# Re-staged software pipeline: centring moved to ScalarE, transposed-quant eviction moved to VectorE, new step order and lags on four engines

A Trainium2 kernel in raw Bass, reviewed for correctness before it was run.

## The reference

~~~python
import numpy as np
import jax
import jax.numpy as jnp
def _softmax(x, axis=-1):
    return jax.nn.softmax(x, axis=axis)
def _gelu(x):
    return jax.nn.gelu(x, approximate=True)
def _silu(x):
    return jax.nn.silu(x)
def _sigmoid(x):
    return jax.nn.sigmoid(x)
def _layernorm(x, axis=-1, eps=1e-05):
    m = jnp.mean(x, axis=axis, keepdims=True)
    v = jnp.var(x, axis=axis, keepdims=True)
    return (x - m) / jnp.sqrt(v + eps)
def _scatter_add(tgt, idx, src, axis=0):
    return tgt.at[idx].add(src)
def _segment_sum(src, seg, n):
    return jax.ops.segment_sum(src, seg, n)
kernel_name = 'mk_xattn_ffn_d1_seqx_r4_abb50d'
def setup_inputs(seed: int=0):
    np.random.seed(seed)
    _w = jnp.asarray
    def _rec_inputs():
        import jax
        import jax.numpy as jnp
        _rk = jax.random.key(seed)
        x = -0.0003929 + 0.9999 * jax.random.normal(jax.random.fold_in(_rk, 1), (16, 112, 256), jnp.float32)
        _lenS = 112 - jax.random.randint(jax.random.fold_in(_rk, 7), (16,), 0, max(1, 112 // 4) + 1, jnp.int32)
        _lenS2 = 375 - jax.random.randint(jax.random.fold_in(_rk, 8), (16,), 0, max(1, 375 // 4) + 1, jnp.int32)
        _ctx_512P = jax.random.normal(jax.random.fold_in(_rk, 11), (16, 16, 128), jnp.float32)
        _ctx_512c = jax.random.dirichlet(jax.random.fold_in(_rk, 511), 0.3 * jnp.ones((16,), jnp.float32), (16, 375))
        _ctx_512t = jnp.einsum('bsk,bkd->bsd', _ctx_512c, _ctx_512P)
        _ctx_512t = _ctx_512t * jax.lax.rsqrt(jnp.mean(jnp.square(_ctx_512t)) + 1e-12) * 0.953939
        ctx_512 = 4.13588e-05 + 0.999923 * (_ctx_512t + 0.3 * jax.random.normal(jax.random.fold_in(_rk, 611), (16, 375, 128), jnp.float32))
        return (x, ctx_512)
    x, ctx_512 = _rec_inputs()
    def _L0_xattn_setup():
        import jax, jax.numpy as jnp
        import numpy as np
        B, LQ, LK = (8, 512, 512)
        QD, KD, VD = (256, 128, 128)
        key = jax.random.key(seed)
        ks = jax.random.split(key, 9)
        s = 0.02
        return {'query': jax.random.normal(ks[0], (B, LQ, QD), jnp.float32), 'key': jax.random.normal(ks[1], (B, LK, KD), jnp.float32), 'value': jax.random.normal(ks[2], (B, LK, VD), jnp.float32), 'Wq': jax.random.normal(ks[3], (QD, QD), jnp.float32) * s, 'bq': jnp.zeros((QD,), jnp.float32), 'Wk': jax.random.normal(ks[4], (KD, QD), jnp.float32) * s, 'bk': jnp.zeros((QD,), jnp.float32), 'Wv': jax.random.normal(ks[5], (VD, QD), jnp.float32) * s, 'bv': jnp.zeros((QD,), jnp.float32)}
    _L0_xattn_all = _L0_xattn_setup()
    _L0_xattn_in = {k: v for k, v in _L0_xattn_all.items() if k in ('Wq', 'bq', 'Wk', 'bk', 'Wv', 'bv')}
    del _L0_xattn_all
    def _L0_ffn_setup():
        import jax, jax.numpy as jnp
        import numpy as np
        FP8_MAX = 448.0
        FP8 = jnp.float8_e4m3fn
        key = jax.random.key(seed)
        kx, kw, kb = jax.random.split(key, 3)
        B, S, D_in, D_out = (4, 2048, 256, 256)
        x = jax.random.normal(kx, (B, S, D_in), dtype=jnp.float32)
        w = jax.random.normal(kw, (D_out, D_in), dtype=jnp.float32) * 0.02
        weight_scale = jnp.maximum(jnp.max(jnp.abs(w)), 1e-12) / FP8_MAX
        weight = (w / weight_scale).astype(FP8)
        bias = jax.random.normal(kb, (D_out,), dtype=jnp.float32) * 0.01
        return {'x': x, 'weight': weight, 'weight_scale': weight_scale, 'bias': bias}
    _L0_ffn_all = _L0_ffn_setup()
    _L0_ffn_in = {k: v for k, v in _L0_ffn_all.items() if k in ('weight', 'weight_scale', 'bias')}
    del _L0_ffn_all
    return {'x': x, 'ctx_512': ctx_512, 'L0_xattn_Wq': _L0_xattn_in['Wq'], 'L0_xattn_bq': _L0_xattn_in['bq'], 'L0_xattn_Wk': _L0_xattn_in['Wk'], 'L0_xattn_bk': _L0_xattn_in['bk'], 'L0_xattn_Wv': _L0_xattn_in['Wv'], 'L0_xattn_bv': _L0_xattn_in['bv'], 'L0_ffn_weight': _L0_ffn_in['weight'], 'L0_ffn_weight_scale': _L0_ffn_in['weight_scale'], 'L0_ffn_bias': _L0_ffn_in['bias']}
def reference(x, ctx_512, L0_xattn_Wq, L0_xattn_bq, L0_xattn_Wk, L0_xattn_bk, L0_xattn_Wv, L0_xattn_bv, L0_ffn_weight, L0_ffn_weight_scale, L0_ffn_bias):
    import jax
    import jax.numpy as jnp
    def _L0_xattn_ref(query, key, value, Wq, bq, Wk, bk, Wv, bv):
        import jax, jax.numpy as jnp
        import numpy as np
        B, LQ, LK = (8, 512, 512)
        QD, KD, VD = (256, 128, 128)
        q = jnp.einsum('bld,de->ble', query, Wq) + bq
        k = jnp.einsum('bld,de->ble', key, Wk) + bk
        v = jnp.einsum('bld,de->ble', value, Wv) + bv
        scores = jnp.einsum('bqe,bke->bqk', q, k)
        attn = jax.nn.softmax(scores, axis=-1)
        out = jnp.einsum('bqk,bke->bqe', attn, v)
        return out
    def _L0_ffn_ref(x, weight, weight_scale, bias):
        import jax, jax.numpy as jnp
        import numpy as np
        FP8_MAX = 448.0
        FP8 = jnp.float8_e4m3fn
        amax = jnp.max(jnp.abs(x), axis=-1, keepdims=True)
        x_scale = jnp.maximum(amax, 1e-12) / FP8_MAX
        qinput = (x / x_scale).astype(FP8)
        A = qinput.astype(x.dtype) * x_scale
        Bm = weight.astype(x.dtype) * weight_scale
        out = jnp.einsum('bsk,nk->bsn', A, Bm) + bias
        return out.astype(x.dtype)
    x = x + _L0_xattn_ref(_layernorm(x, axis=-1), ctx_512, ctx_512, L0_xattn_Wq, L0_xattn_bq, L0_xattn_Wk, L0_xattn_bk, L0_xattn_Wv, L0_xattn_bv)
    x = x + _L0_ffn_ref(_layernorm(x, axis=-1), L0_ffn_weight, L0_ffn_weight_scale, L0_ffn_bias)
    return x
_drawn_inputs = setup_inputs
def setup_inputs(seed=0):
    import zlib
    import numpy as np
    out = dict(_drawn_inputs(seed))
    spreads = {'L0_xattn_bq': (0.0, 0.377), 'L0_xattn_bk': (0.0, 0.8), 'L0_xattn_bv': (0.0, 0.1)}
    factors = {'L0_ffn_bias': 5.937}
    for name, (base, spread) in spreads.items():
        noise = np.random.default_rng([zlib.crc32(name.encode()), seed]).standard_normal(out[name].shape)
        drawn = base * np.exp(spread * noise) if base else spread * noise
        out[name] = jnp.asarray(drawn.astype(out[name].dtype))
    for name, factor in factors.items():
        out[name] = (out[name] * factor).astype(out[name].dtype)
    return out
~~~

## The kernel before

This version passed the check below.

~~~python
import concourse.bass as bass
from concourse import mybir
from contextlib import ExitStack
B, Q, DX = 16, 112, 256
K, DC = 375, 128
KP, KJ = 125, 3
PAIRS = B // 2
XC = DX // 128
FP8_MAX = 448.0
EPS = 1e-5
AMAX_FLOOR = 1e-12
CENTRE = -float(DX)
PAST = 2
GROUPS = (range(0, 1), range(1, 2), range(2, 4), range(4, 6), range(6, PAIRS))
def pairs_in(g):
    return slice(GROUPS[g].start, GROUPS[g].stop)
def groups_with(p):
    return sum(1 for pairs in GROUPS if pairs.start <= p.n)
class Pair:
    def __init__(self, half, k):
        self.half, self.k = half, k
    def back(self, pairs):
        return Pair(self.half, self.k - pairs)
    @property
    def n(self):
        return 2 * self.half + self.k
    @property
    def side(self):
        return self.k % 2
    @property
    def turn(self):
        return self.half + self.k // 2
    def exists(self):
        return not isinstance(self.half, int) or 0 <= self.n < PAIRS
def count(p, per=1, h=None, before=0):
    return 2 * per * p.half + (per * (p.k + PAST) + (per if h is None else h + 1) - before)
def xattn_ffn_kernel(nc, x, ctx, ctx_t, wq_t, wk_t, wv, bq, bv, w_t, w_scale, bias, out):
    fp32, bf16 = mybir.dt.float32, mybir.dt.bfloat16
    u8, u16, u32 = mybir.dt.uint8, mybir.dt.uint16, mybir.dt.uint32
    ALU, ACT, AX = mybir.AluOpType, mybir.ActivationFunctionType, mybir.AxisListType
    stack = ExitStack()
    with stack:
        def sb(name, shape, dt=fp32):
            return stack.enter_context(nc.sbuf_tensor(name, shape, dt))
        def ps(name, shape, dt=fp32):
            return stack.enter_context(nc.psum_tensor(name, shape, dt))
        def sem(name):
            return stack.enter_context(nc.semaphore(name))
        ident = sb("ident", [128, 128])
        ident_b = sb("ident_b", [128, 128], bf16)
        warm = sb("warm", [128, 512], bf16)
        wq_ts = sb("wq_ts", [128, XC, DX])
        wk_ts = sb("wk_ts", [128, XC, DC])
        bq_s = sb("bq_s", [128, XC])
        wqk = sb("wqk", [128, XC, DC])
        bqk = sb("bqk", [128, 1])
        wv_s = sb("wv_s", [128, DX])
        bv_b = sb("bv_b", [Q, DX])
        bias_b = sb("bias_b", [Q, DX])
        ws_s = sb("ws_s", [Q, 1])
        ws_neg = sb("ws_neg", [Q, 1])
        eps_s = sb("eps_s", [Q, 1])
        w8 = sb("w8", [128, XC, DX], u8)
        w_bits = sb("w_bits", [128, XC, DX], u16)
        w_mag = sb("w_mag", [128, XC, DX], u16)
        w_sign = sb("w_sign", [128, XC, DX], u16)
        w_sub = sb("w_sub", [128, XC, DX], bf16)
        w_abs = sb("w_abs", [128, XC, DX], bf16)
        w_b = sb("w_b", [128, XC, DX], bf16)
        x_s = sb("x_s", [Q, PAIRS, 2, DX])
        ctx_s = sb("ctx_s", [KP, PAIRS, 2, KJ, DC])
        ctx_ts = sb("ctx_ts", [DC, PAIRS, 2, K])
        stats_1 = sb("stats_1", [Q, PAIRS, 2, 6])
        moments_1 = sb("moments_1", [Q, PAIRS, 2, 2])
        log_var_1 = sb("log_var_1", [Q, PAIRS, 2])
        rstd_1 = sb("rstd_1", [Q, PAIRS, 2])
        def two(name, shape, dt=fp32):
            return [sb(f"{name}_{i}", shape, dt) for i in range(2)]
        xn = two("xn", [Q, 2, DX])
        xn_t = two("xn_t", [128, XC, 2 * Q])
        tq_t = two("tq_t", [DC, 2, Q])
        xb = two("xb", [Q, 2, DX])
        x1 = two("x1", [Q, 2, DX])
        x1b = two("x1b", [Q, 2, DX])
        sum_2 = two("sum_2", [Q, 2])
        xc = two("xc", [Q, 2, DX])
        square_sum = two("square_sum", [Q, 2])
        log_var_2 = two("log_var_2", [Q, 2])
        rstd_2 = two("rstd_2", [Q, 2])
        abs_max = two("abs_max", [Q, 2])
        q_step = two("q_step", [Q, 2])
        q_scale = two("q_scale", [Q, 2])
        out_scale = two("out_scale", [Q, 2])
        magnitude = two("magnitude", [Q, 2, DX], bf16)
        magic = two("magic", [Q, 2, DX], bf16)
        shifted = two("shifted", [Q, 2, DX])
        quant = two("quant", [Q, 2, DX], bf16)
        quant_t = two("quant_t", [128, XC, 2, Q], bf16)
        out_s = two("out_s", [Q, 2, DX])
        neg_max = sb("neg_max", [Q, 4])
        row_sum = sb("row_sum", [Q, 4])
        row_inv = sb("row_inv", [Q, 4])
        probs = two("probs", [Q, K])
        probs_t = two("probs_t", [KP, KJ, Q])
        pc_t = two("pc_t", [DC, Q])
        squares = sb("squares", [Q, DX])
        ps_x = ps("ps_x", [128, 512])
        ps_s = [ps(f"ps_s{i}", [128, 512]) for i in range(2)]
        ps_p = ps("ps_p", [128, 512])
        ps_o = [ps(f"ps_o{i}", [128, 512]) for i in range(2)]
        ps_q = ps("ps_q", [128, 1024], bf16)
        ps_f = ps("ps_f", [128, 512])
        wqk_in, wv_in, w8_in = sem("wqk_in"), sem("wv_in"), sem("w8_in")
        bv_in, bias_in, ws_in = sem("bv_in"), sem("bias_in"), sem("ws_in")
        x_in = [sem(f"x_in{i}") for i in range(len(GROUPS))]
        stats_ready, moments_ready = sem("stats_ready"), sem("moments_ready")
        log_var_1_ready, rstd_1_ready = sem("log_var_1_ready"), sem("rstd_1_ready")
        ctx_in = [sem(f"ctx_in{i}") for i in range(PAIRS)]
        ctx_t_in = [sem(f"ctx_t_in{i}") for i in range(PAIRS)]
        stored = [sem(f"stored{i}") for i in range(2)]
        ident_set, ident_ready, wqk_made, wqk_ready = sem("ident_set"), sem("ident_ready"), sem("wqk_made"), sem("wqk_ready")
        eps_ready, ws_ready, w_step = sem("eps_ready"), sem("ws_ready"), sem("w_step")
        warm_set, second_quant_ready = sem("warm_set"), sem("second_quant_ready")
        counted = {"dve": [], "act": [], "pool": [], "pe": []}
        def counting(engine, name, per=1):
            counted[engine].append((sem(name), per))
            return counted[engine][-1][0]
        def start_counts(engine, name):
            for s, per in counted[name]:
                engine.sem_inc(s, PAST * per)
        pc_ready = counting("dve", "pc_ready", 2)
        max_ready = counting("dve", "max_ready", 2)
        inv_ready = counting("dve", "inv_ready")
        x1_ready = counting("dve", "x1_ready", 2)
        abs_max_ready = counting("dve", "abs_max_ready")
        q_step_ready = counting("dve", "q_step_ready")
        q_scale_ready = counting("dve", "q_scale_ready")
        out_scale_ready = counting("dve", "out_scale_ready")
        magic_ready = counting("dve", "magic_ready")
        shifted_ready = counting("dve", "shifted_ready", 2)
        out_ready = counting("dve", "out_ready", 2)
        xt_ready = counting("act", "xt_ready")
        tq_ready = counting("act", "tq_ready")
        probs_ready = counting("act", "probs_ready", 2)
        probs_t_ready = counting("act", "probs_t_ready", 2)
        square_sum_ready = counting("act", "square_sum_ready", 2)
        log_var_2_ready = counting("act", "log_var_2_ready")
        rstd_2_ready = counting("act", "rstd_2_ready")
        magnitude_ready = counting("act", "magnitude_ready", 2)
        quant_t_ready = counting("act", "quant_t_ready")
        xn_ready = counting("pool", "xn_ready")
        xb_ready = counting("pool", "xb_ready")
        xc_ready = counting("pool", "xc_ready", 2)
        x1b_ready = counting("pool", "x1b_ready")
        quant_ready = counting("pool", "quant_ready")
        xt_made = counting("pe", "xt_made")
        tq_made = counting("pe", "tq_made")
        scores_made = counting("pe", "scores_made", 2)
        probs_t_made = counting("pe", "probs_t_made", 2)
        pc_made = counting("pe", "pc_made", 2)
        attn_made = counting("pe", "attn_made", 2)
        quant_t_made = counting("pe", "quant_t_made")
        linear_made = counting("pe", "linear_made")
        ctx_rows = ctx.rearrange("(n h) (p j) d -> n p h j d", h=2, j=KJ)
        ctx_cols = ctx_t.rearrange("(n h) d k -> n d h k", h=2)
        x_all = x.rearrange("(n h) q d -> q n h d", h=2)
        out_rows = out.rearrange("(n h) q d -> n q h d", h=2)
        KP0 = 112
        LAST_LAG = 5
        def pipeline(engine, steps):
            for u in range(PAIRS + LAST_LAG):
                steps(Pair(0, u))
        def in_step(u, n):
            return isinstance(u.half, int) and u.n == n
        def is_last(p):
            return isinstance(p.half, int) and p.n == PAIRS - 1
        def run(stage, p, *h):
            if p.exists():
                stage(p, *h)
        block = stack.enter_context(nc.Block())
        @block.sync
        def _(sp):
            def load_x(g):
                sp.dma_start(x_s[:, pairs_in(g)], x_all[:, pairs_in(g)]).then_inc(x_in[g], 16)
            def load_ctx_t(n):
                sp.dma_start(ctx_ts[:, n], ctx_cols[n]).then_inc(ctx_t_in[n], 16)
            def load_ctx(n):
                sp.dma_start(ctx_s[0:KP0, n], ctx_rows[n, 0:KP0]).then_inc(ctx_in[n], 16)
                sp.dma_start(ctx_s[KP0:KP, n], ctx_rows[n, KP0:KP]).then_inc(ctx_in[n], 16)
            def store(p):
                sp.wait_ge(out_ready, count(p, 2))
                sp.dma_start(out_rows[p.n], out_s[p.side][:]).then_inc(stored[p.side], 16)
            load_x(0)
            sp.dma_start(wk_ts[:], wk_t.rearrange("(c p) n -> p c n", p=128)).then_inc(wqk_in, 16)
            sp.dma_start(wq_ts[:], wq_t.rearrange("(c p) n -> p c n", p=128)).then_inc(wqk_in, 16)
            sp.dma_start(bq_s[:], bq).then_inc(wqk_in, 16)
            sp.dma_start(w8[:], w_t.rearrange("(c p) n -> p c n", p=128)).then_inc(w8_in, 16)
            load_ctx_t(0)
            load_x(1)
            sp.dma_start(bv_b[:], bv.rearrange("(a n) -> a n", a=1).broadcast_to([Q, DX])).then_inc(bv_in, 16)
            load_ctx(0)
            sp.dma_start(wv_s[:], wv).then_inc(wv_in, 16)
            load_ctx_t(1)
            load_x(2)
            load_ctx(1)
            sp.dma_start(bias_b[:], bias.rearrange("(a n) -> a n", a=1).broadcast_to([Q, DX])).then_inc(bias_in, 16)
            sp.dma_start(ws_s[:], w_scale.broadcast_to([Q, 1])).then_inc(ws_in, 16)
            load_ctx_t(2)
            load_ctx(2)
            load_x(3)
            load_ctx_t(3)
            load_ctx(3)
            load_x(4)
            for n in range(4, PAIRS):
                load_ctx_t(n)
                load_ctx(n)
            for n in range(PAIRS):
                store(Pair(0, n))
            for i in range(2):
                sp.wait_ge(stored[i], 16 * (1 + PAIRS // 2))
        @block.gpsimd
        def _(pool):
            def normalise_1(p):
                pool.wait_ge(moments_ready, groups_with(p))
                pool.wait_ge(rstd_1_ready, groups_with(p))
                pool.wait_ge(xt_made, count(p.back(2)))
                for h in range(2):
                    last = pool.tensor_scalar(xn[p.side][:, h], x_s[:, p.n, h], moments_1[:, p.n, h, 0:1],
                                              rstd_1[:, p.n, h:h + 1], ALU.subtract, ALU.mult)
                last.then_inc(xn_ready, 1)
            def add_bv(p):
                pool.wait_ge(bv_in, 16)
                pool.wait_ge(x_in[groups_with(p) - 1], 16)
                pool.wait_ge(x1_ready, count(p.back(2), 2))
                pool.tensor_tensor(xb[p.side][:], x_s[:, p.n], bv_b[:].unsqueeze(1).broadcast_to([Q, 2, DX]),
                                   ALU.add).then_inc(xb_ready, 1)
            def centre_2(p, h):
                pool.wait_ge(x1_ready, count(p, 2, h))
                pool.wait_ge(square_sum_ready, count(p.back(2), 2))
                pool.wait_ge(shifted_ready, count(p.back(2), 2))
                pool.tensor_scalar(xc[p.side][:, h], x1[p.side][:, h], CENTRE, sum_2[p.side][:, h:h + 1],
                                   ALU.mult, ALU.add).then_inc(xc_ready, 1)
            def add_bias(p):
                pool.wait_ge(bias_in, 16)
                pool.wait_ge(x1_ready, count(p, 2))
                pool.wait_ge(out_ready, count(p.back(2), 2))
                pool.tensor_tensor(x1b[p.side][:], x1[p.side][:], bias_b[:].unsqueeze(1).broadcast_to([Q, 2, DX]),
                                   ALU.add).then_inc(x1b_ready, 1)
            def unshift(p):
                batches = 1 if is_last(p) else 2
                pool.wait_ge(shifted_ready, count(p, 2, batches - 1))
                pool.wait_ge(quant_t_made, count(p.back(2)))
                pool.tensor_tensor(quant[p.side][:, 0:batches], shifted[p.side][:, 0:batches],
                                   magic[p.side][:, 0:batches], ALU.subtract).then_inc(quant_ready, 1)
            def steps(u):
                run(add_bv, u.back(2))
                run(normalise_1, u)
                run(centre_2, u.back(3), 0)
                run(centre_2, u.back(3), 1)
                run(add_bias, u.back(4))
                run(unshift, u.back(4))
            start_counts(pool, "pool")
            for m in (ident, ident_b):
                pool.memset(m[:], 0.0).then_inc(ident_set, 1)
            for n, m in enumerate((ident, ident_b)):
                pool.wait_ge(ident_set, n + 1)
                pool.affine_select(out=m[:], in_=m[:], compare_op=ALU.not_equal, fill=1.0, base=0,
                                   pattern=[[-1, 128]], channel_multiplier=1).then_inc(ident_ready, 1)
            pipeline(pool, steps)
        @block.scalar
        def _(act):
            def take_rstd_1(g):
                act.wait_ge(moments_ready, g + 1)
                act.activation(log_var_1[:, pairs_in(g)], moments_1[:, pairs_in(g), :, 1], ACT.Ln,
                               bias=eps_s[:, 0:1]).then_inc(log_var_1_ready, 1)
                act.wait_ge(log_var_1_ready, g + 1)
                act.activation(rstd_1[:, pairs_in(g)], log_var_1[:, pairs_in(g)], ACT.Exp,
                               scale=-0.5).then_inc(rstd_1_ready, 1)
            def evict_wqk():
                act.wait_ge(wqk_made, 1)
                act.activation(wqk[:], ps_s[0][:, 0:XC * DC], ACT.Copy).then_inc(wqk_ready, 1)
            def evict_bqk():
                act.wait_ge(wqk_made, 2)
                act.activation(bqk[:], ps_s[1][:, 0:1], ACT.Copy).then_inc(wqk_ready, 1)
            def evict_xt(p):
                act.wait_ge(xt_made, count(p))
                act.wait_ge(tq_made, count(p.back(2)))
                act.activation(xn_t[p.side][:], ps_x[:, 0:XC * 2 * Q], ACT.Copy).then_inc(xt_ready, 1)
            def evict_tq(p):
                act.wait_ge(tq_made, count(p))
                act.wait_ge(wqk_ready, 2)
                act.wait_ge(scores_made, count(p.back(2), 2))
                act.activation(tq_t[p.side][:], ps_x[:, 0:2 * Q], ACT.Identity, bias=bqk[:, 0:1]).then_inc(tq_ready, 1)
            def exp(p, h):
                slot = 2 * p.side + h
                act.wait_ge(max_ready, count(p, 2, h))
                act.wait_ge(probs_t_made, count(p.back(1), 2, h))
                act.activation(probs[h][:], ps_s[h][0:Q, 0:K], ACT.Exp, bias=neg_max[:, slot:slot + 1],
                               accum_out=row_sum[:, slot:slot + 1]).then_inc(probs_ready, 1)
            def evict_probs_t(p, h):
                act.wait_ge(probs_t_made, count(p, 2, h))
                act.wait_ge(pc_made, count(p.back(1), 2, h))
                act.activation(probs_t[h][:], ps_p[0:KP, 0:KJ * Q], ACT.Copy).then_inc(probs_t_ready, 1)
            def sum_squares(p, h):
                act.wait_ge(xc_ready, count(p, 2, h))
                act.wait_ge(square_sum_ready, count(p, 2, h, before=1))
                act.activation(squares[:], xc[p.side][:, h], ACT.Square,
                               accum_out=square_sum[p.side][:, h:h + 1]).then_inc(square_sum_ready, 1)
            def take_log_2(p):
                act.wait_ge(square_sum_ready, count(p, 2))
                act.activation(log_var_2[p.side][:], square_sum[p.side][:], ACT.Ln, bias=eps_s[:, 0:1],
                               scale=1.0 / (DX * CENTRE * CENTRE)).then_inc(log_var_2_ready, 1)
            def take_rstd_2(p):
                act.wait_ge(log_var_2_ready, count(p))
                act.wait_ge(out_scale_ready, count(p.back(2)))
                act.activation(rstd_2[p.side][:], log_var_2[p.side][:], ACT.Exp, scale=-0.5).then_inc(rstd_2_ready, 1)
            def take_magnitude(p, h):
                act.wait_ge(q_scale_ready, count(p))
                act.wait_ge(magic_ready, count(p.back(2)))
                act.activation(magnitude[p.side][:, h], xc[p.side][:, h], ACT.Abs,
                               scale=q_scale[p.side][:, h:h + 1]).then_inc(magnitude_ready, 1)
            def evict_quant_t(p):
                act.wait_ge(quant_t_made, count(p))
                act.wait_ge(linear_made, count(p.back(2)))
                act.activation(quant_t[p.side][:], ps_q[:, 0:XC * 2 * Q], ACT.Copy).then_inc(quant_t_ready, 1)
            def steps(u):
                if in_step(u, 0):
                    take_rstd_1(0)
                    evict_wqk()
                run(exp, u.back(1), 0)
                run(take_magnitude, u.back(3), 1)
                run(take_log_2, u.back(3))
                run(evict_xt, u)
                if in_step(u, 0):
                    evict_bqk()
                    take_rstd_1(1)
                run(take_rstd_2, u.back(3))
                run(evict_probs_t, u.back(1), 0)
                run(exp, u.back(1), 1)
                run(evict_tq, u)
                if in_step(u, 1):
                    take_rstd_1(2)
                if in_step(u, 3):
                    take_rstd_1(3)
                if in_step(u, 5):
                    take_rstd_1(4)
                run(evict_quant_t, u.back(4))
                run(sum_squares, u.back(2), 0)
                run(evict_probs_t, u.back(1), 1)
                run(sum_squares, u.back(2), 1)
                run(take_magnitude, u.back(2), 0)
            act.preload_act_table_set("natural_log_exp_and_others")
            start_counts(act, "act")
            act.wait_ge(eps_ready, 1)
            pipeline(act, steps)
        @block.vector
        def _(dve):
            def take_moments_1(g):
                dve.wait_ge(x_in[g], 16)
                for n in GROUPS[g]:
                    for h in range(2):
                        last = dve.bn_stats(stats_1[:, n, h], x_s[:, n, h])
                last.then_inc(stats_ready, 1)
                dve.wait_ge(stats_ready, g + 1)
                for n in GROUPS[g]:
                    for h in range(2):
                        last = dve.bn_aggr(moments_1[:, n, h], stats_1[:, n, h])
                last.then_inc(moments_ready, 1)
            def evict_pc(p, h):
                dve.wait_ge(pc_made, count(p, 2, h))
                dve.wait_ge(attn_made, count(p.back(1), 2, h))
                dve.tensor_copy(pc_t[h][:], ps_o[h][:, 0:Q]).then_inc(pc_ready, 1)
            def row_max(p, h):
                slot = 2 * p.side + h
                dve.wait_ge(scores_made, count(p, 2, h))
                dve.tensor_reduce(neg_max[:, slot:slot + 1], ps_s[h][0:Q, 0:K], AX.X, ALU.max,
                                  negate=True).then_inc(max_ready, 1)
            def invert_sums(p):
                at = slice(2 * p.side, 2 * p.side + 2)
                dve.wait_ge(probs_ready, count(p, 2))
                dve.reciprocal(row_inv[:, at], row_sum[:, at]).then_inc(inv_ready, 1)
            def residual_1(p, h):
                slot = 2 * p.side + h
                dve.wait_ge(attn_made, count(p, 2, h))
                dve.wait_ge(inv_ready, count(p))
                dve.wait_ge(xb_ready, count(p))
                dve.wait_ge(xc_ready, count(p.back(2), 2))
                dve.wait_ge(x1b_ready, count(p.back(2)))
                dve.scalar_tensor_tensor(x1[p.side][:, h], ps_o[h][0:Q, DC:DC + DX], row_inv[:, slot:slot + 1],
                                         xb[p.side][:, h], ALU.mult, ALU.add,
                                         accum_out=sum_2[p.side][:, h:h + 1]).then_inc(x1_ready, 1)
            def take_abs_max(p):
                dve.wait_ge(xc_ready, count(p, 2))
                dve.tensor_reduce(abs_max[p.side][:], xc[p.side][:], AX.X, ALU.max,
                                  apply_absolute_value=True).then_inc(abs_max_ready, 1)
            def take_q_step(p):
                dve.wait_ge(abs_max_ready, count(p))
                dve.tensor_scalar(q_step[p.side][:], abs_max[p.side][:], -CENTRE * AMAX_FLOOR * EPS ** 0.5,
                                  1.0 / FP8_MAX, ALU.max, ALU.mult).then_inc(q_step_ready, 1)
            def take_q_scale(p):
                dve.wait_ge(q_step_ready, count(p))
                dve.wait_ge(magnitude_ready, count(p.back(2), 2))
                dve.reciprocal(q_scale[p.side][:], q_step[p.side][:]).then_inc(q_scale_ready, 1)
            def take_out_scale(p):
                dve.wait_ge(rstd_2_ready, count(p))
                dve.scalar_tensor_tensor(out_scale[p.side][:], q_step[p.side][:], ws_neg[:, 0:1], rstd_2[p.side][:],
                                         ALU.mult, ALU.mult).then_inc(out_scale_ready, 1)
            def take_magic(p):
                dve.wait_ge(magnitude_ready, count(p, 2))
                dve.wait_ge(quant_ready, count(p.back(2)))
                dve.tensor_scalar(magic[p.side][:], magnitude[p.side][:], 1.5 * 2.0 ** -6, 2.0 ** 20,
                                  ALU.max, ALU.mult).then_inc(magic_ready, 1)
            def shift(p, h):
                dve.wait_ge(magic_ready, count(p))
                dve.scalar_tensor_tensor(shifted[p.side][:, h], xc[p.side][:, h], q_scale[p.side][:, h:h + 1],
                                         magic[p.side][:, h], ALU.mult, ALU.add).then_inc(shifted_ready, 1)
            def unshift_second(p):
                dve.wait_ge(shifted_ready, count(p, 2))
                dve.wait_ge(quant_t_made, count(p.back(2)))
                dve.tensor_tensor(quant[p.side][:, 1], shifted[p.side][:, 1], magic[p.side][:, 1],
                                  ALU.subtract).then_inc(second_quant_ready, 1)
            def residual_2(p, h):
                dve.wait_ge(linear_made, count(p))
                dve.wait_ge(x1b_ready, count(p))
                dve.wait_ge(out_scale_ready, count(p))
                dve.wait_ge(stored[p.side], 16 * (p.turn + 1))
                dve.scalar_tensor_tensor(out_s[p.side][:, h], ps_f[0:Q, h * DX:(h + 1) * DX],
                                         out_scale[p.side][:, h:h + 1], x1b[p.side][:, h],
                                         ALU.mult, ALU.add).then_inc(out_ready, 1)
            def decode_weights():
                def after(i):
                    dve.wait_ge(w_step, i)
                dve.wait_ge(w8_in, 16)
                dve.tensor_copy(w_bits[:], w8[:]).then_inc(w_step, 1)
                after(1)
                dve.tensor_scalar(w_mag[:], w_bits[:], 0x7F, 4, ALU.bitwise_and, ALU.logical_shift_left).then_inc(w_step, 1)
                dve.tensor_scalar(w_sign[:], w_bits[:], 0x80, 8, ALU.bitwise_and, ALU.logical_shift_left).then_inc(w_step, 1)
                after(2)
                dve.tensor_scalar(w_sub[:], w_mag[:], 7.0 * 2 ** 4, 2.0 ** -13, ALU.min, ALU.mult).then_inc(w_step, 1)
                after(4)
                dve.scalar_tensor_tensor(w_abs[:], w_mag[:].bitcast(bf16), 2.0 ** 120, w_sub[:],
                                         ALU.mult, ALU.max).then_inc(w_step, 1)
                after(5)
                dve.tensor_tensor(w_b[:].bitcast(u16), w_abs[:].bitcast(u16), w_sign[:],
                                  ALU.bitwise_or).then_inc(w_step, 1)
            def scale_weight_scale():
                dve.wait_ge(ws_in, 16)
                dve.tensor_scalar(ws_neg[:], ws_s[:], 1.0 / CENTRE, None, ALU.mult).then_inc(ws_ready, 1)
                dve.wait_ge(ws_ready, 1)
            def steps(u):
                if in_step(u, 0):
                    take_moments_1(0)
                    decode_weights()
                    take_moments_1(1)
                run(evict_pc, u.back(1), 0)
                run(take_q_scale, u.back(2))
                run(row_max, u, 0)
                run(residual_2, u.back(4), 0)
                run(residual_2, u.back(4), 1)
                run(row_max, u, 1)
                run(evict_pc, u.back(1), 1)
                run(take_out_scale, u.back(3))
                run(take_magic, u.back(3))
                run(residual_1, u.back(1), 0)
                run(residual_1, u.back(1), 1)
                run(shift, u.back(3), 0)
                run(shift, u.back(3), 1)
                if is_last(u.back(3)):
                    unshift_second(u.back(3))
                if in_step(u, 0):
                    take_moments_1(2)
                if in_step(u, 2):
                    scale_weight_scale()
                    take_moments_1(3)
                if in_step(u, 4):
                    take_moments_1(4)
                run(take_abs_max, u.back(1))
                run(invert_sums, u)
                run(take_q_step, u.back(1))
            dve.memset(warm[:], 0.0).then_inc(warm_set, 1)
            start_counts(dve, "dve")
            for i in range(2):
                dve.sem_inc(stored[i], 16)
            dve.memset(eps_s[:], EPS).then_inc(eps_ready, 1)
            pipeline(dve, steps)
        @block.tensor
        def _(pe):
            def keep_warm(products):
                for _ in range(products):
                    pe.matmul(ps_f[:], warm[:, 0:128], warm[:], start=True, stop=True)
            def transpose_x(p):
                pe.wait_ge(xn_ready, count(p))
                pe.wait_ge(tq_ready, count(p.back(1)))
                for c in range(XC):
                    for h in range(2):
                        at = (2 * c + h) * Q
                        last = pe.transpose(ps_x[:, at:at + Q], xn[p.side][:, h, 128 * c:128 * (c + 1)], ident[0:Q, 0:Q])
                last.then_inc(xt_made, 1)
            def project(p):
                pe.wait_ge(wqk_ready, 1)
                pe.wait_ge(xt_ready, count(p))
                for c in range(XC):
                    last = pe.matmul(ps_x[:, 0:2 * Q], wqk[:, c], xn_t[p.side][:, c], start=c == 0, stop=c == XC - 1)
                last.then_inc(tq_made, 1)
            def score(p, h):
                pe.wait_ge(tq_ready, count(p))
                pe.wait_ge(ctx_t_in[p.n], 16)
                pe.wait_ge(probs_ready, count(p.back(1), 2, h))
                pe.matmul(ps_s[h][0:Q, 0:K], tq_t[p.side][:, h], ctx_ts[:, p.n, h], start=True, stop=True)\
                    .then_inc(scores_made, 1)
            def transpose_probs(p, h):
                pe.wait_ge(probs_ready, count(p, 2, h))
                pe.wait_ge(probs_t_ready, count(p, 2, h, before=1))
                for j in range(KJ):
                    last = pe.transpose(ps_p[0:KP, j * Q:(j + 1) * Q], probs[h][:, j * KP:(j + 1) * KP], ident[0:Q, 0:Q])
                last.then_inc(probs_t_made, 1)
            def attend(p, h):
                pe.wait_ge(probs_t_ready, count(p, 2, h))
                pe.wait_ge(ctx_in[p.n], 32)
                pe.wait_ge(x1_ready, count(p.back(1), 2, h))
                for j in range(KJ):
                    last = pe.matmul(ps_o[h][:, 0:Q], ctx_s[:, p.n, h, j], probs_t[h][:, j], start=j == 0, stop=j == KJ - 1)
                last.then_inc(pc_made, 1)
            def value(p, h):
                pe.wait_ge(wv_in, 16)
                pe.wait_ge(pc_ready, count(p, 2, h))
                pe.matmul(ps_o[h][0:Q, DC:DC + DX], pc_t[h][:], wv_s[:], start=True, stop=True).then_inc(attn_made, 1)
            def transpose_quant(p):
                pe.wait_ge(quant_ready, count(p))
                if is_last(p):
                    pe.wait_ge(second_quant_ready, 1)
                pe.wait_ge(quant_t_ready, count(p.back(1)))
                for c in range(XC):
                    for h in range(2):
                        at = (2 * c + h) * Q
                        last = pe.transpose(ps_q[:, at:at + Q], quant[p.side][:, h, 128 * c:128 * (c + 1)], ident_b[0:Q, 0:Q])
                last.then_inc(quant_t_made, 1)
            def linear(p):
                pe.wait_ge(w_step, 6)
                pe.wait_ge(quant_t_ready, count(p))
                pe.wait_ge(out_ready, count(p.back(1), 2))
                for h in range(2):
                    for c in range(XC):
                        last = pe.matmul(ps_f[0:Q, h * DX:(h + 1) * DX], quant_t[p.side][:, c, h], w_b[:, c],
                                         start=c == 0, stop=c == XC - 1)
                last.then_inc(linear_made, 1)
            def steps(u):
                run(score, u.back(1), 0)
                run(linear, u.back(5))
                run(score, u.back(1), 1)
                run(attend, u.back(2), 1)
                run(transpose_x, u)
                if in_step(u, 0):
                    make_bqk()
                    keep_warm(2)
                run(value, u.back(2), 0)
                run(transpose_probs, u.back(1), 0)
                run(value, u.back(2), 1)
                run(project, u)
                if in_step(u, 0):
                    keep_warm(1)
                run(transpose_quant, u.back(4))
                run(attend, u.back(1), 0)
                run(transpose_probs, u.back(1), 1)
            def make_bqk():
                for e in range(XC):
                    last = pe.matmul(ps_s[1][:, 0:1], wk_ts[:, e], bq_s[:, e:e + 1], start=e == 0, stop=e == XC - 1)
                last.then_inc(wqk_made, 1)
            start_counts(pe, "pe")
            pe.wait_ge(warm_set, 1)
            keep_warm(7)
            pe.wait_ge(wqk_in, 48)
            for i in range(XC):
                for e in range(XC):
                    last = pe.matmul(ps_s[0][:, i * DC:(i + 1) * DC], wq_ts[:, e, 128 * i:128 * (i + 1)], wk_ts[:, e],
                                     start=e == 0, stop=e == XC - 1)
            last.then_inc(wqk_made, 1)
            pe.wait_ge(ident_ready, 2)
            pipeline(pe, steps)
def kernel(x, ctx_512, L0_xattn_Wq, L0_xattn_bq, L0_xattn_Wk, L0_xattn_bk, L0_xattn_Wv, L0_xattn_bv,
           L0_ffn_weight, L0_ffn_weight_scale, L0_ffn_bias):
    import numpy as np
    import concourse.bacc as bacc
    from concourse.bass_utils import run_bass_kernel_spmd
    ctx = np.asarray(ctx_512)
    arrays = {
        "x": np.asarray(x),
        "ctx": ctx,
        "ctx_t": ctx.reshape(B, KP, KJ, DC).transpose(0, 3, 2, 1).reshape(B, DC, K),
        "wq_t": np.asarray(L0_xattn_Wq).T,
        "wk_t": np.asarray(L0_xattn_Wk).T,
        "wv": np.asarray(L0_xattn_Wv),
        "bq": np.asarray(L0_xattn_bq).reshape(XC, 128).T,
        "bv": np.asarray(L0_xattn_bv),
        "w_t": np.asarray(L0_ffn_weight).T.view(np.uint8),
        "w_scale": np.asarray(L0_ffn_weight_scale).reshape(1, 1),
        "bias": np.asarray(L0_ffn_bias),
    }
    arrays = {f"in_{k}": np.ascontiguousarray(v) for k, v in arrays.items()}
    nc = bacc.Bacc("TRN2", target_bir_lowering=False, num_devices=1)
    args = [nc.dram_tensor(k, v.shape, mybir.dt.from_np(v.dtype), kind="ExternalInput").ap() for k, v in arrays.items()]
    args.append(nc.dram_tensor("out_0", (B, Q, DX), mybir.dt.float32, kind="ExternalOutput").ap())
    xattn_ffn_kernel(nc, *args)
    return run_bass_kernel_spmd(nc, [arrays], core_ids=[0]).results[0]["out_0"]
~~~

## The change

The change rebalances the engines of the pair pipeline. The second layer norm's centring leaves GpSimd for ScalarE as an Identity activation with `scale=CENTRE` and the row sum as bias. The PSUM eviction of the transposed quantised activations leaves ScalarE for VectorE. The lags and order inside each engine's `steps` are reset so that quantisation, the linear layer and the second residual meet inputs produced well ahead, and `linear` now trails by four steps instead of five.

~~~diff
--- before.py
+++ after.py
@@ -136,22 +136,22 @@
         q_step_ready = counting("dve", "q_step_ready")
         q_scale_ready = counting("dve", "q_scale_ready")
         out_scale_ready = counting("dve", "out_scale_ready")
         magic_ready = counting("dve", "magic_ready")
+        quant_t_ready = counting("dve", "quant_t_ready")
         shifted_ready = counting("dve", "shifted_ready", 2)
         out_ready = counting("dve", "out_ready", 2)
         xt_ready = counting("act", "xt_ready")
         tq_ready = counting("act", "tq_ready")
         probs_ready = counting("act", "probs_ready", 2)
         probs_t_ready = counting("act", "probs_t_ready", 2)
+        xc_ready = counting("act", "xc_ready", 2)
         square_sum_ready = counting("act", "square_sum_ready", 2)
         log_var_2_ready = counting("act", "log_var_2_ready")
         rstd_2_ready = counting("act", "rstd_2_ready")
         magnitude_ready = counting("act", "magnitude_ready", 2)
-        quant_t_ready = counting("act", "quant_t_ready")
         xn_ready = counting("pool", "xn_ready")
         xb_ready = counting("pool", "xb_ready")
-        xc_ready = counting("pool", "xc_ready", 2)
         x1b_ready = counting("pool", "x1b_ready")
         quant_ready = counting("pool", "quant_ready")
         xt_made = counting("pe", "xt_made")
         tq_made = counting("pe", "tq_made")
@@ -233,14 +233,8 @@
                 pool.wait_ge(x_in[groups_with(p) - 1], 16)
                 pool.wait_ge(x1_ready, count(p.back(2), 2))
                 pool.tensor_tensor(xb[p.side][:], x_s[:, p.n], bv_b[:].unsqueeze(1).broadcast_to([Q, 2, DX]),
                                    ALU.add).then_inc(xb_ready, 1)
-            def centre_2(p, h):
-                pool.wait_ge(x1_ready, count(p, 2, h))
-                pool.wait_ge(square_sum_ready, count(p.back(2), 2))
-                pool.wait_ge(shifted_ready, count(p.back(2), 2))
-                pool.tensor_scalar(xc[p.side][:, h], x1[p.side][:, h], CENTRE, sum_2[p.side][:, h:h + 1],
-                                   ALU.mult, ALU.add).then_inc(xc_ready, 1)
             def add_bias(p):
                 pool.wait_ge(bias_in, 16)
                 pool.wait_ge(x1_ready, count(p, 2))
                 pool.wait_ge(out_ready, count(p.back(2), 2))
@@ -253,13 +247,11 @@
                 pool.tensor_tensor(quant[p.side][:, 0:batches], shifted[p.side][:, 0:batches],
                                    magic[p.side][:, 0:batches], ALU.subtract).then_inc(quant_ready, 1)
             def steps(u):
                 run(add_bv, u.back(2))
+                run(unshift, u.back(5))
                 run(normalise_1, u)
-                run(centre_2, u.back(3), 0)
-                run(centre_2, u.back(3), 1)
-                run(add_bias, u.back(4))
-                run(unshift, u.back(4))
+                run(add_bias, u.back(5))
             start_counts(pool, "pool")
             for m in (ident, ident_b):
                 pool.memset(m[:], 0.0).then_inc(ident_set, 1)
             for n, m in enumerate((ident, ident_b)):
@@ -300,8 +292,13 @@
             def evict_probs_t(p, h):
                 act.wait_ge(probs_t_made, count(p, 2, h))
                 act.wait_ge(pc_made, count(p.back(1), 2, h))
                 act.activation(probs_t[h][:], ps_p[0:KP, 0:KJ * Q], ACT.Copy).then_inc(probs_t_ready, 1)
+            def centre_2(p, h):
+                act.wait_ge(x1_ready, count(p, 2, h))
+                act.wait_ge(shifted_ready, count(p.back(2), 2))
+                act.activation(xc[p.side][:, h], x1[p.side][:, h], ACT.Identity,
+                               bias=sum_2[p.side][:, h:h + 1], scale=CENTRE).then_inc(xc_ready, 1)
             def sum_squares(p, h):
                 act.wait_ge(xc_ready, count(p, 2, h))
                 act.wait_ge(square_sum_ready, count(p, 2, h, before=1))
                 act.activation(squares[:], xc[p.side][:, h], ACT.Square,
@@ -318,37 +315,34 @@
                 act.wait_ge(q_scale_ready, count(p))
                 act.wait_ge(magic_ready, count(p.back(2)))
                 act.activation(magnitude[p.side][:, h], xc[p.side][:, h], ACT.Abs,
                                scale=q_scale[p.side][:, h:h + 1]).then_inc(magnitude_ready, 1)
-            def evict_quant_t(p):
-                act.wait_ge(quant_t_made, count(p))
-                act.wait_ge(linear_made, count(p.back(2)))
-                act.activation(quant_t[p.side][:], ps_q[:, 0:XC * 2 * Q], ACT.Copy).then_inc(quant_t_ready, 1)
             def steps(u):
                 if in_step(u, 0):
                     take_rstd_1(0)
                     evict_wqk()
                 run(exp, u.back(1), 0)
                 run(take_magnitude, u.back(3), 1)
-                run(take_log_2, u.back(3))
                 run(evict_xt, u)
                 if in_step(u, 0):
                     evict_bqk()
                     take_rstd_1(1)
-                run(take_rstd_2, u.back(3))
+                run(take_log_2, u.back(4))
                 run(evict_probs_t, u.back(1), 0)
                 run(exp, u.back(1), 1)
+                run(centre_2, u.back(2), 0)
+                run(centre_2, u.back(2), 1)
                 run(evict_tq, u)
                 if in_step(u, 1):
                     take_rstd_1(2)
                 if in_step(u, 3):
                     take_rstd_1(3)
                 if in_step(u, 5):
                     take_rstd_1(4)
-                run(evict_quant_t, u.back(4))
+                run(take_rstd_2, u.back(4))
+                run(sum_squares, u.back(3), 1)
+                run(evict_probs_t, u.back(1), 1)
                 run(sum_squares, u.back(2), 0)
-                run(evict_probs_t, u.back(1), 1)
-                run(sum_squares, u.back(2), 1)
                 run(take_magnitude, u.back(2), 0)
             act.preload_act_table_set("natural_log_exp_and_others")
             start_counts(act, "act")
             act.wait_ge(eps_ready, 1)
@@ -413,8 +407,12 @@
             def shift(p, h):
                 dve.wait_ge(magic_ready, count(p))
                 dve.scalar_tensor_tensor(shifted[p.side][:, h], xc[p.side][:, h], q_scale[p.side][:, h:h + 1],
                                          magic[p.side][:, h], ALU.mult, ALU.add).then_inc(shifted_ready, 1)
+            def evict_quant_t(p):
+                dve.wait_ge(quant_t_made, count(p))
+                dve.wait_ge(linear_made, count(p.back(2)))
+                dve.tensor_copy(quant_t[p.side][:], ps_q[:, 0:XC * 2 * Q]).then_inc(quant_t_ready, 1)
             def unshift_second(p):
                 dve.wait_ge(shifted_ready, count(p, 2))
                 dve.wait_ge(quant_t_made, count(p.back(2)))
                 dve.tensor_tensor(quant[p.side][:, 1], shifted[p.side][:, 1], magic[p.side][:, 1],
@@ -451,33 +449,34 @@
                 if in_step(u, 0):
                     take_moments_1(0)
                     decode_weights()
                     take_moments_1(1)
+                run(take_out_scale, u.back(4))
                 run(evict_pc, u.back(1), 0)
+                run(take_q_step, u.back(2))
+                run(invert_sums, u.back(1))
                 run(take_q_scale, u.back(2))
                 run(row_max, u, 0)
                 run(residual_2, u.back(4), 0)
+                run(row_max, u, 1)
                 run(residual_2, u.back(4), 1)
-                run(row_max, u, 1)
                 run(evict_pc, u.back(1), 1)
-                run(take_out_scale, u.back(3))
-                run(take_magic, u.back(3))
+                run(evict_quant_t, u.back(3))
+                run(take_magic, u.back(2))
                 run(residual_1, u.back(1), 0)
                 run(residual_1, u.back(1), 1)
-                run(shift, u.back(3), 0)
-                run(shift, u.back(3), 1)
-                if is_last(u.back(3)):
-                    unshift_second(u.back(3))
+                run(shift, u.back(2), 0)
+                run(shift, u.back(2), 1)
+                if is_last(u.back(2)):
+                    unshift_second(u.back(2))
                 if in_step(u, 0):
                     take_moments_1(2)
                 if in_step(u, 2):
                     scale_weight_scale()
                     take_moments_1(3)
                 if in_step(u, 4):
                     take_moments_1(4)
                 run(take_abs_max, u.back(1))
-                run(invert_sums, u)
-                run(take_q_step, u.back(1))
             dve.memset(warm[:], 0.0).then_inc(warm_set, 1)
             start_counts(dve, "dve")
             for i in range(2):
                 dve.sem_inc(stored[i], 16)
@@ -545,23 +544,23 @@
                                          start=c == 0, stop=c == XC - 1)
                 last.then_inc(linear_made, 1)
             def steps(u):
                 run(score, u.back(1), 0)
-                run(linear, u.back(5))
                 run(score, u.back(1), 1)
-                run(attend, u.back(2), 1)
                 run(transpose_x, u)
                 if in_step(u, 0):
                     make_bqk()
                     keep_warm(2)
+                run(attend, u.back(2), 1)
+                run(transpose_quant, u.back(4))
+                run(transpose_probs, u.back(1), 0)
                 run(value, u.back(2), 0)
-                run(transpose_probs, u.back(1), 0)
                 run(value, u.back(2), 1)
                 run(project, u)
                 if in_step(u, 0):
                     keep_warm(1)
-                run(transpose_quant, u.back(4))
                 run(attend, u.back(1), 0)
+                run(linear, u.back(4))
                 run(transpose_probs, u.back(1), 1)
             def make_bqk():
                 for e in range(XC):
                     last = pe.matmul(ps_s[1][:, 0:1], wk_ts[:, e], bq_s[:, e:e + 1], start=e == 0, stop=e == XC - 1)
~~~

## The check

The check is the build for the chip, then a run in the instruction-level simulator with its race detector on. The run must end, and the outputs must be finite and agree with the reference within bounds. The ways it can end:

A. it passes
B. a data race: two accesses to the same memory (SBUF, PSUM or DRAM) that nothing orders, a PSUM bank conflict among them
C. a semaphore race: a wait that different increments can meet, or an increment or clear that is not ordered with a wait and can change what the wait sees
D. deadlock or hang: instructions wait on each other for ever, whether the build finds the cycle, the simulator stops, or the run times out
E. NaN or inf turns up in an output or on the way
F. wrong values: finite, but they differ from the reference by more than the check allows
G. a read of memory that was never written or still holds another tile's data, or an access out of bounds
H. the build refuses the kernel: no space, an operand or instruction that the hardware rules do not allow, or a check of the builder such as low-precision accumulation
I. the chip stops the program with an error

## The review, before the run

Notation: "DVE 4" is VectorE's trip u=4. Every engine runs its list in order, and a `wait_ge` holds back everything behind it.

**Counts.** The moved semaphores `xc_ready` (per 2) and `quant_t_ready` are registered under their new engines, so `start_counts` still pre-loads 4 and 2. Half-pair increments stay in order: `sum_squares(u.back(3), 1)` comes before `sum_squares(u.back(2), 0)`, and `take_magnitude` keeps the same pattern.

**xc.** `centre_2` dropped its `square_sum_ready` wait. `take_log_2(u.back(4))` runs earlier in the same ACT trip and waits for both halves of that older pair. The `shifted_ready` wait covers the VectorE readers and `take_magnitude`. Safe.

**x1, sum_2.** `residual_1` waits on `xc_ready` and `x1b_ready` of pair p-2. No overwrite hazard.

**PSUM.** Each bank is handed over by a wait:
- `ps_q`: `transpose_quant` waits on `quant_t_ready` of p-1.
- `ps_f`: `linear` waits on `out_ready` of p-1.
- `ps_o`: `attend` waits on `x1_ready` of p-1, and `value` waits on `pc_ready`.
- `ps_s`: `score` waits on `probs_ready` of p-1.

**q_step.** `take_q_step(p)` now follows `take_out_scale(p-2)` on VectorE with no wait proving the older read complete. This is a same-engine write after read on an in-order queue. It is a small race-detector risk.

**row_sum, row_inv.** `invert_sums` one trip later is still ahead of the `max_ready` that lets `exp` reuse the slot.

**Numerics.** Identity with scale and bias computes the same CENTRE·x1 + sum. The bf16 PSUM-to-SBUF `tensor_copy` is legal.

**Wait cycles.** In steady state, DVE s needs ACT up to s+1, PE s+1 and Pool up to s+2. For `residual_1` the last reach is new. `residual_1(u.back(1))` at DVE s does `dve.wait_ge(x1b_ready, count(p.back(2)))`, which needs `add_bias(s-3)`. With `run(add_bias, u.back(5))` that call sits in Pool s+2, after `run(normalise_1, u)`. So `residual_1` at DVE s now depends on `normalise_1(s+2)`; before the change it depended on `normalise_1(s+1)`.

The one-off statistics did not move with it:

- DVE 3: `residual_1(2)` needs `add_bias(0)` in Pool 5, behind `normalise_1(5)`. `groups_with` gives 4, and `take_moments_1(3)` ran in DVE 2. This passes.
- DVE 4: `residual_1(3, 0)` needs `x1b_ready` ≥ 1+2+1 = 4. The preload is 2 and `add_bias(0)` makes it 3, so `add_bias(1)` is required. That is in Pool 6, behind `normalise_1(6)`.
- `normalise_1(6)` does `pool.wait_ge(moments_ready, groups_with(p))`. Group starts 0, 1, 2, 4 and 6 are all ≤ 6, so it needs 5.
- The fifth increment is `take_moments_1(4)` under `if in_step(u, 4)`. In DVE 4 that stands after `residual_1` and `shift`. VectorE is parked at `residual_1(3, 0)` and never reaches it.

The cycle is VectorE waiting for `x1b_ready` 4 (value 3) and GpSimd waiting for `moments_ready` 5 (value 4).

There is a second cycle through ScalarE. `take_rstd_1(4)` is in ACT 5, after `centre_2(3, 0)`, which waits for `x1_ready` 11 (value 10) from the same blocked `residual_1(3, 0)`. `normalise_1(6)` also needs that `rstd_1_ready`. PE then stops at `attend(4, 0)` on the same `x1_ready`.

Nothing earlier stops the engines short of that point. `evict_quant_t(1)` in DVE 4 needs `unshift(1)`, which Pool 6 runs before `normalise_1(6)`. `take_magic(2)` gets its magnitudes from ACT 4 and the start of ACT 5.

In the old order `add_bias(1)` sat in Pool 5 behind `normalise_1(5)`, which needs only four groups. That explains why the previous version ran.

Least trusted place: `run(add_bias, u.back(5))` behind `run(normalise_1, u)`, against the unmoved `take_moments_1(4)` and `take_rstd_1(4)`. A repair would put `add_bias` ahead of `normalise_1`, or take both statistics a trip earlier.

Chances: A 2%, B 4%, C 1%, D 91%, E 0.5%, F 0.5%, G 0.5%, H 0.4%, I 0.1%.

Forecast: D

## The result

The version failed with a data race.

~~~text
RaceCondition: Single-core race (core 0)
WRITE(q_step_0) without proper synchronization with prior op READ(q_step_0) which is DVE instruction #71, but this WRITE is only synchronized with DVE instructions through #70.
Prior Instruction I-798 : DVE TensorScalarPtr wait:S[rstd_2_ready]>=3 out=[dt.float32@out_scale_0_set:[[2, 112], [1, 2]]] in=[dt.float32@q_step_0_set:[[2, 112], [1, 2]], dt.float32@ws_neg_set:[[1, 112], [1, 1]], dt.float32@rstd_2_0_set:[[2, 112], [1, 2]]] op0=AluOpType.mult reverse0=False op1=AluOpType.mult reverse1=False apply_transpose=False is_tensor_scalar_addr=False is_scalar_tensor_tensor=True is_tensor_tensor_scan=False negate_second_output=False  update:S[out_scale_ready]++1
Current Instruction I-803 : DVE TensorScalarPtr wait:S[abs_max_ready]>=5 out=[dt.float32@q_step_0_set:[[2, 112], [1, 2]]] in=[dt.float32@abs_max_0_set:[[2, 112], [1, 2]], 0.0000000000008095430810031051, 0.002232142857142857] op0=AluOpType.max reverse0=False op1=AluOpType.mult reverse1=False apply_transpose=False is_tensor_scalar_addr=False is_scalar_tensor_tensor=False is_tensor_tensor_scan=False negate_second_output=False  update:S[q_step_ready]++1
~~~

## The repair

A later version passed the same check. Against the failing version:

~~~diff
--- before.py
+++ after.py
@@ -334,9 +334,9 @@
                 run(evict_tq, u)
                 if in_step(u, 1):
                     take_rstd_1(2)
-                if in_step(u, 3):
+                if in_step(u, 2):
                     take_rstd_1(3)
-                if in_step(u, 5):
+                if in_step(u, 4):
                     take_rstd_1(4)
                 run(take_rstd_2, u.back(4))
                 run(sum_squares, u.back(3), 1)
@@ -389,6 +389,7 @@
                                   apply_absolute_value=True).then_inc(abs_max_ready, 1)
             def take_q_step(p):
                 dve.wait_ge(abs_max_ready, count(p))
+                dve.wait_ge(out_scale_ready, count(p.back(2)))
                 dve.tensor_scalar(q_step[p.side][:], abs_max[p.side][:], -CENTRE * AMAX_FLOOR * EPS ** 0.5,
                                   1.0 / FP8_MAX, ALU.max, ALU.mult).then_inc(q_step_ready, 1)
             def take_q_scale(p):
@@ -470,10 +471,11 @@
                     unshift_second(u.back(2))
                 if in_step(u, 0):
                     take_moments_1(2)
+                if in_step(u, 1):
+                    take_moments_1(3)
                 if in_step(u, 2):
                     scale_weight_scale()
-                    take_moments_1(3)
-                if in_step(u, 4):
+                if in_step(u, 3):
                     take_moments_1(4)
                 run(take_abs_max, u.back(1))
             dve.memset(warm[:], 0.0).then_inc(warm_set, 1)
~~~

## Which parts matter

Each of these was run through the same check:

- only the part of the repair at lines 337 to 339 (from `if in_step(u, 3):`) of the failing version: deadlocked ("DeadlockException: Deadlock detected! / simulate(): machine quiescent with 7 timeline(s) still parked — deadlock: /   core 0 I-1260: parked on SemWait { wait: SyncWait { sync_type: semaphore, id: 157, ant_name: Some("probs_t_ready"), wait_mode: sem_ge_imm, wait_value: Some(8), wait_reg: None }, receive_overhead_ns: 12 }")
- only the part of the repair at lines 392 to 392 (from `dve.tensor_scalar(q_step[p.side][:], abs_max[p.side][:], -CENTRE * AMA`) of the failing version: deadlocked ("DeadlockException: Deadlock detected! / simulate(): machine quiescent with 18 timeline(s) still parked — deadlock: /   core 0 I-1401: parked on DeviceAcquire { device: Engine { engine: PE, component: WAIT_STAGE }, role: OTHER, parts: DeviceParts { mask: 65535, mode: 0 } }")
- only the part of the repair at lines 473 to 476 (from `if in_step(u, 2):`) of the failing version: failed with a data race, as before
- the repair without its part at lines 337 to 339 (from `if in_step(u, 3):`) of the failing version: deadlocked ("DeadlockException: Deadlock detected! / simulate(): machine quiescent with 18 timeline(s) still parked — deadlock: /   core 0 I-1401: parked on DeviceAcquire { device: Engine { engine: PE, component: WAIT_STAGE }, role: OTHER, parts: DeviceParts { mask: 65535, mode: 0 } }")
- the repair without its part at lines 392 to 392 (from `dve.tensor_scalar(q_step[p.side][:], abs_max[p.side][:], -CENTRE * AMA`) of the failing version: failed with a data race, as before
- the repair without its part at lines 473 to 476 (from `if in_step(u, 2):`) of the failing version: deadlocked ("DeadlockException: Deadlock detected! / simulate(): machine quiescent with 7 timeline(s) still parked — deadlock: /   core 0 I-1268: parked on SemWait { wait: SyncWait { sync_type: semaphore, id: 157, ant_name: Some("probs_t_ready"), wait_mode: sem_ge_imm, wait_value: Some(8), wait_reg: None }, receive_overhead_ns: 12 }")

## Why

**The fault.** The new VectorE `steps` puts these three lines at the head of each trip:

- `run(take_out_scale, u.back(4))`
- `run(evict_pc, u.back(1), 0)`
- `run(take_q_step, u.back(2))`

`take_out_scale` reads `q_step[p.side]`. Two lines later `take_q_step`, for the pair two later, writes the same buffer. Its only wait is `dve.wait_ge(abs_max_ready, count(p))`.

**The tool's numbers.** `count(p)` is p + 3. The writer's `abs_max_ready` ≥ 5 is therefore pair 2, and the reader's `rstd_2_ready` ≥ 3 is pair 0. Both run in trip 4 on side 0.

VectorE compute instructions, counted from 1, go as follows:

- 2 memsets before the pipeline.
- 24 in trip 0, 8 in trip 1, 22 in trip 2 and 14 in trip 3, which makes 70.
- The last one in trip 3 is `take_abs_max` of pair 2, so it is #70.
- Trip 4 opens with `take_out_scale` of pair 0, so it is #71.

The writer's wait on `abs_max_ready` reaches #70 and stops one short of the reader. The waits of `evict_pc` between them are on PE semaphores, and nothing on those paths waits for pair 0's `out_scale_ready`.

**Why the old order passed.** The same two pairs met in one trip there too, but `take_abs_max` of the writer's pair ran in that trip, after `take_out_scale` and just ahead of `take_q_step`. The writer's own wait on `abs_max_ready` therefore reached a VectorE instruction later than the read. `take_magic` and `shift` also stood between the two: `shift` has `dve.wait_ge(magic_ready, count(p))`, and `take_magic` came after `take_out_scale`. The new order runs `take_q_step` one trip after its `take_abs_max`, with `take_out_scale` between them, and ahead of `take_magic` and `shift`. Both covers are lost.

**The repair.** The added `dve.wait_ge(out_scale_ready, count(p.back(2)))` removes the race. For pair 2 it needs 3, which is the preload of 2 plus the increment of #71. That increment comes from an earlier instruction of the same queue, so the wait adds no cycle. It orders the write after the read completes, so it is a cure. The runs agree: the repair without it still races, and with it alone the run reports a deadlock in place of the race.

**The other lines cure a second fault, a deadlock behind the race.** With the `q_step` wait alone the kernel deadlocks. By the code, these waits close on each other:

- VectorE, trip 4: `residual_1` of pair 3 waits for `x1b_ready` ≥ 4, and stands before `take_moments_1(4)`.
- GpSimd, trip 6: `normalise_1` of pair 6 waits for five groups in both `moments_ready` and `rstd_1_ready`. It stands before `add_bias` of pair 1, which would give that fourth count.
- ScalarE, trip 5: `centre_2` of pair 3 waits for that `residual_1`, and stands before `take_rstd_1(4)`.

In the failing version the race comes first, because `take_q_step` precedes `residual_1` in trip 4.

Both moves are needed. Moving only the moments on top of the wait still deadlocks. Moving only ScalarE's lines deadlocks earlier:

- ScalarE in trip 2 waits at `take_rstd_1(3)` for `moments_ready` ≥ 4, ahead of `evict_probs_t` of pair 1, half 1.
- PE in trip 3 waits at `attend` of that half for `probs_t_ready` ≥ 8, the value printed.
- VectorE in trip 2 waits at `evict_pc` of that half, ahead of `take_moments_1(3)`.

This stops in VectorE's trip 2, so the race in trip 4 is never reached.

**Not settled.** Each of the two statistics parts moves groups 3 and 4 together, so no run says whether group 3 had to move. The PE `WAIT_STAGE` message names no semaphore, so the cycle behind it is read from the code.

## On a chip

No harm from this race is shown: reader and writer are on one in-order queue with `evict_pc` between them, and the Trainium skill's VectorE page measures stale data only for a same-engine read after a write, which one intervening instruction removed; it reports nothing on a later instruction's write after a read. The wait cycle behind the race would, by the code, hang a chip as well.

## The review in hindsight

The review found the racing pair and then priced it away: "This is a same-engine write after read on an in-order queue. It is a small race-detector risk", with B at 4%. It took it as likely, without checking, that queue order would satisfy the detector. The kernel itself hints the other way, though for reads after writes: `shift` waits on `magic_ready` and `invert_sums` feeds `residual_1` through `inv_ready`, all on VectorE. Asking which wait used to cover the old order would have led to `abs_max_ready` in `take_q_step` itself, which used to reach past the read, and to `magic_ready` in `shift`, and to the loss of both.

It also never asked which fault comes first. Both lie in VectorE's trip 4: `take_q_step` is third in the list, while the `residual_1` it blamed comes after the evictions and `take_magic`.

The deadlock it worked out is real. The run with only the `q_step` wait deadlocks, and the repair moves both `take_moments_1(4)` and `take_rstd_1(4)`, as the review proposed. It therefore named the cause of the race, chose D for a true second fault, and got the letter wrong on order and on weight.

## What to carry to other kernels

When steps are reordered inside one engine's queue, list for each buffer the wait that used to cover its reuse, same-engine write after read included; that cover may be the writer's own wait, which no longer reaches past the read, or a wait inside a step that now runs later. This check's race detector did not take VectorE's queue order as proof here: the writer needs an explicit drain before it, or a wait reaching the reader or a later compute instruction of that engine. When two faults are found, place both in code order before forecasting, because a race at the head of a trip can be reported before a wait cycle further down is reached. When lags change, retrace the one-off steps tied to fixed trips, since a producer left in its old trip can end up behind its own consumer.
